# A change to a kernel

A Trainium2 kernel in raw Bass for eight cores. Each change is traced through the code before it is run; then its result is given, and at the end why.

## The inputs

From the reference program:

~~~python
kernel_name = 'mk_lm_tower_d2_tok_ids256_r4_a35104'
~~~

The reference program's inputs, by name, type and shape, before any split over the cores:

~~~text
x: int32 [16, 512]
itok_BS_0_255: int32 [16, 512]
itok_BS_0_511: int32 [16, 512]
itok_BS_0_127: int32 [16, 512]
itok_BS_0_63: int32 [16, 512]
itok_BS_0_3: int32 [16, 512]
L0_tok_E_et: float32 [64, 16]
L0_tok_E_fc: float32 [64, 16]
L0_tok_E_sc: float32 [128, 16]
L0_tok_E_of: float32 [128, 16]
L0_tok_E_tt: float32 [64, 16]
L0_tok_E_rc: float32 [4, 16]
L0_tok_W: float32 [64, 96]
L0_tok_b: float32 [64]
L0_tok_gamma: float32 [64]
L0_tok_beta: float32 [64]
L0_attn_fwd_log_real: float32 [64]
L0_attn_fwd_imag: float32 [64]
L0_attn_fwd_log_Delta: float32 [64]
L0_attn_fwd_B_real: float32 [64, 64]
L0_attn_fwd_B_imag: float32 [64, 64]
L0_attn_fwd_C_real: float32 [64, 64]
L0_attn_fwd_C_imag: float32 [64, 64]
L0_attn_fwd_D: float32 [64]
L0_attn_bwd_log_real: float32 [64]
L0_attn_bwd_imag: float32 [64]
L0_attn_bwd_log_Delta: float32 [64]
L0_attn_bwd_B_real: float32 [64, 64]
L0_attn_bwd_B_imag: float32 [64, 64]
L0_attn_bwd_C_real: float32 [64, 64]
L0_attn_bwd_C_imag: float32 [64, 64]
L0_attn_bwd_D: float32 [64]
L0_ffn_Wq_pk: float32 [64, 512]
L0_ffn_pk_keys: float32 [2, 64, 8, 32]
L0_ffn_Wq: float32 [64, 512]
L0_ffn_keys_table: float32 [32768, 64]
L0_ffn_values_table: float32 [32768, 64]
L0_ffn_Wo: float32 [512, 64]
L1_attn_qkv_w: float32 [64, 192]
L1_attn_qkv_b: float32 [192]
L1_attn_proj_w: float32 [64, 64]
L1_attn_proj_b: float32 [64]
L1_ffn_router_w: float32 [8, 64]
L1_ffn_w1: float32 [8, 64, 64]
L1_ffn_b1: float32 [8, 64]
L1_ffn_w2: float32 [8, 64, 64]
L1_ffn_b2: float32 [8, 64]
~~~

## The kernel

This version passes the check below. Parts that the changes do not touch are left out, as marked.

~~~python
from contextlib import ExitStack
import numpy as np
import concourse.bass as bass
from concourse import mybir
F32 = mybir.dt.float32
F32R = mybir.dt.float32r
F16 = mybir.dt.float16
BF16 = mybir.dt.bfloat16
I32 = mybir.dt.int32
ALU = mybir.AluOpType
ACT = mybir.ActivationFunctionType
AX = mybir.AxisListType
P = 128
CORES = 8
BATCH, S, D = 16, 512, 64
B = BATCH // CORES
TT = S // P
NT = B * TT
# ... lines 19 to 23 left out
EMB = 96
H = 8
DK = 32
NK = 64
JT = NK * NK // P
TOPK = 16
SHIFT = 44.0
CAP = 2 * SHIFT
# ... lines 32 to 38 stand in the diff
TAIL_LOADS = 8
EXPERTS = 8
class Chain:
    def __init__(self, eng, sem, base=0):
        self.eng, self.sem, self.base, self.n = eng, sem, base, 0
    def add(self, ins):
        ins.then_inc(self.sem, 1)
        self.n += 1
        return self.base + self.n
    def after(self, count):
        self.eng.wait_ge(self.sem, count)
    def wait(self):
        self.after(self.base + self.n)
    def link(self, ins):
        self.add(ins)
        self.wait()
def warm_up(nc, k, n, out=7):
    for _ in range(n):
        nc.tensor.matmul(k["bank"][out][:, 0:P], k["ident"][:], k["ident"][:], start=True, stop=True)
def half_table(mem, i):
    tiles, at = slice(i * JT // 2, (i + 1) * JT // 2), slice(splits(i * JT // 2), splits((i + 1) * JT // 2))
    return (mem["table"][:, 0, tiles].rearrange("p (u s) d -> p u s d", s=GROUP)[:, :, 0:SPLIT],
            mem["thigh"][:, 0, at].rearrange("p (u s) d -> p u s d", s=SPLIT),
            mem["tlow"][:, 0, at].rearrange("p (u s) d -> p u s d", s=SPLIT))
def measure(nc, k, ch, g, to):
    norm, V = k["norm"], nc.vector
# ... lines 65 to 71 left out
    at = slice(g * TT, (g + 1) * TT)
    V.tensor_scalar(norm["var"][:, at], norm["mean_var"][:, at, 1], EPS, None, ALU.add).then_inc(norm["measured"], 1)
    ch.link(V.tensor_tensor(to[:, at, :], k["h"][:, at, :], bcast(norm["mean_var"][:, at, 0:1], [P, TT, D]), ALU.subtract))
def deviate(nc, k, act, turn, g):
    norm, at = k["norm"], slice(g * TT, (g + 1) * TT)
    act.wait_ge(norm["measured"], B * turn + g + 1)
    nc.scalar.activation(norm["std"][:, at], norm["var"][:, at], ACT.Sqrt).then_inc(norm["rooted"], 1)
def normalise(nc, k, e, ch, turn, g, to):
    norm, V, at = k["norm"], nc.vector, slice(g * TT, (g + 1) * TT)
    e.wait_ge(norm["rooted"], B * turn + g + 1)
    ch.link(V.reciprocal(norm["scale"][:, at], norm["std"][:, at]))
    return V.tensor_tensor(to[:, at, :], to[:, at, :], bcast(norm["scale"][:, at].unsqueeze(2), [P, TT, D]), ALU.mult)
def bcast(ap, shape):
    return ap.broadcast_to(shape)
def program(nc, io, out):
    with ExitStack() as ctx:
        def sb(name, shape, dt=F32, scope=ctx):
            return scope.enter_context(nc.sbuf_tensor(name, shape, dt))
        bank = [ctx.enter_context(nc.psum_tensor(f"bank{i}", [P, 512], F32)) for i in range(8)]
# ... lines 91 to 119 left out
        with ExitStack() as mem:
            k["mem"] = {
                "xt": sb("k_xt", [P, B * S], F32R, scope=mem),
                "keyhigh": sb("k_keyhigh", [P, H, 2 * NK], F32R, scope=mem),
                "keylow": sb("k_keylow", [P, H, 2 * NK], F32R, scope=mem),
# ... lines 125 to 134 left out
                "loaded": [mem.enter_context(nc.semaphore(f"k_table{i}")) for i in range(2)],
            }
            with ExitStack() as ssm:
                k["ssm"] = {
# ... lines 139 to 144 left out
                    "keyw": sb("keyw", [D, H, 2 * NK], scope=ssm),
# ... lines 146 to 154 left out
def front(nc, io, k):
    bank, ssm, mem, h, ident = k["bank"], k["ssm"], k["mem"], k["h"], k["ident"]
    COL, ROWTAB, INW, EMBED, KEYS = bank[0], bank[1], bank[2], bank[3:3 + B], bank[6:8]
    ANGLES = FINE + S // FINE
    POOL_HOT, ACT_HOT = (0, 1), (2, 3)
    with ExitStack() as c:
        def sb(name, shape, dt=F32):
            return c.enter_context(nc.sbuf_tensor(name, shape, dt))
# ... lines 163 to 193 left out
        keys = sb("keys", [DK, 2 * H, NK])
# ... lines 195 to 198 left out
        ones_ready, sums_ready, mean_ready, tern_ready, rowtab_ready, pieced, hot_pool, hot_act, off_ready, z_ready, z_copied = (
            sem(x) for x in ("ones", "sums", "mean", "tern", "rowtab", "pieced", "hotpool", "hotact", "off", "z", "copied"))
        rates, decays, radius, angles, sines, unit, inverse, coeff, g_ready, inw_ready, inw_copied = (
            sem(x) for x in ("rates", "decays", "radius", "angles", "sines", "unit", "inverse", "coeff", "g", "inw", "inwcopied"))
        merged, copied, masks, dve, pch, thigh, blank = (
            sem(x) for x in ("merged", "keycopied", "masks", "dve", "pch", "thigh", "blank"))
# ... lines 205 to 209 left out
        def fine(f):
            return bcast(trig[:, f, :, 0:FINE].unsqueeze(2), SHAPE)
        def coarse(f):
            return bcast(trig[:, f, :, FINE:].unsqueeze(3), SHAPE)
# ... lines 214 to 218 left out
        def _(sp):
# ... lines 220 to 223 left out
            for chn, parts in VOCAB.items():
                for which, first, n in parts:
                    sp.dma_start(ids[first:first + n, chn], bcast(io[f"id{which}"].unsqueeze(0), [n, B, S])).then_inc(ids_in, 16)
            for dst, src in ((wt[EMB:EMB + 1, :], io["w_bias"]), (tab[:], io["tables_t"])):
                sp.dma_start(dst, src).then_inc(tables_in, 16)
            for dst, src in ((ident[:], io["ident"]), (bx[:], io["ssm_b"]), (cx[:], io["ssm_c"]), (dx[:], io["ssm_d"]),
                             (sgn[:], io["sign_half"]), (ssm["gamma_beta"][:], io["gamma_beta"])):
                sp.dma_start(dst, src).then_inc(ssm_in, 16)
            for dst, src in ((wpk[:], io["wq_pk_t"]), (keys[:], io["pk_keys_t"])):
                sp.dma_start(dst, src).then_inc(keys_in, 16)
            for dst, src in ((mem["sel"][:], io["pair_sel"]), (mem["ident16"][:], io["ident16"]), (ssm["wq"][:], io["wq"]),
                             (mem["wo"][0:D], io["wo"]), (selz32[:], io["tile_sel"]), (causal[:], io["causal"])):
                sp.dma_start(dst, src).then_inc(consts_in, 16)
            tail = k["tail"]
            for dst, src in ((ssm["w2in"], "w2"), (tail["vmask"], "half_rows"), (tail["wqk"], "w_qk"),
                             (tail["wv"], "w_v"), (tail["wp"], "w_p"), (tail["hmask"], "head_rows"),
                             (tail["router"], "router_t"), (tail["w1"], "w1")):
                sp.dma_start(dst[:], io[src]).then_inc(tail["loaded"], 16)
# ... lines 242 to 245 left out
        def _(act):
            A = nc.scalar
            act.wait_ge(rates_in, 16)
            A.activation(v(LR), prm[:, :, 0], ACT.Exp).then_inc(rates, 1)
            A.activation(v(DEL), prm[:, :, 2], ACT.Exp).then_inc(rates, 1)
            act.wait_ge(decays, 2)
            A.activation(v(R), v(AD), ACT.Exp).then_inc(radius, 1)
            A.activation(ssm["decay"][:], v(AD), ACT.Exp).then_inc(radius, 1)
            act.wait_ge(ids_in, 7 * 16)
            for i, chn in enumerate(ACT_HOT):
                n = ROWS[chn]
                A.activation(off[0:n, i], ids[0:n, chn].rearrange("p b t -> p (b t)"), ACT.Abs, bias=rowid[0:n, chn:chn + 1],
                             scale=-1.0).then_inc(off_ready, 1)
                act.wait_ge(off_ready, i + 1)
                A.activation(hot[0:n, chn].rearrange("p b t -> p (b t)"), off[0:n, i], ACT.Relu, bias=1.0, scale=-1.0).then_inc(hot_act, 1)
            act.wait_ge(angles, 1)
            A.activation(trig[:].rearrange("p f d n -> p (f d n)"), ang[:].rearrange("p f d n -> p (f d n)"), ACT.Sin).then_inc(sines, 1)
            for b in range(B):
                act.wait_ge(z_ready, b + 1)
                A.activation(h[:, b * TT:(b + 1) * TT, :], EMBED[b][:, 0:TT * D].rearrange("p (t d) -> p t d", t=TT),
# ... lines 266 to 273 stand in the diff
            raw, high, _ = first_table(0)
            A.activation(high, raw, ACT.Copy).then_inc(thigh, 1)
            act.wait_ge(inw_ready, 1)
            A.activation(ssm["inw"][:], INW[0:D, :].rearrange("p (d j s) -> p d j s", d=2, j=2), ACT.Copy).then_inc(inw_copied, 1)
            for b in range(B):
                deviate(nc, k, act, AFFINE, b)
        @block.tensor
        def _(pe):
# ... lines 282 to 303 left out
            for i in range(2 * H):
                last = T_.matmul(KEYS[i // H][0:D, (i % H) * NK:(i % H + 1) * NK], wpk[:, i, :], keys[:, i, :],
# ... lines 306 to 314 left out
        def _(pool):
            G = nc.gpsimd
            ch = Chain(pool, pch)
            def tt(o, a, b, op):
                return ch.add(G.tensor_tensor(o, a, b, op))
            def ts(o, a, s1, s2, op0, op1=None):
                return ch.add(G.tensor_scalar(o, a, s1, s2, op0, op1) if op1 is not None else G.tensor_scalar(o, a, s1, s2, op0))
            G.memset(ones[:], 1.0).then_inc(ones_ready, 1)
            pool.wait_ge(ids_in, 7 * 16)
            for chn in POOL_HOT:
                n = ROWS[chn]
                G.tensor_scalar(hot[0:n, chn].rearrange("p b t -> p (b t)"), ids[0:n, chn].rearrange("p b t -> p (b t)"),
                                rowid[0:n, chn:chn + 1], None, ALU.is_equal).then_inc(hot_pool, 1)
            pool.wait_ge(consts_in, 6 * 16)
            G.tensor_copy(mem["cmask"][:], causal[:]).then_inc(masks, 1)
            pool.wait_ge(blank, 1)
            G.tensor_copy(mem["selz"][0:3 * TT], selz32[:]).then_inc(masks, 1)
            pool.wait_ge(ssm_in, 6 * 16)
            G.tensor_copy(k["identb"][:], ident[:]).then_inc(masks, 1)
            pool.wait_ge(inverse, 1)
# ... lines 335 to 351 left out
            tt(v(CR), v(T0), v(T1), ALU.subtract)
            tt(v(CI), v(T), v(U), ALU.add)
            ch.wait()
            G.tensor_scalar(v(SCI), v(CI), sgn[:, 0:1], None, ALU.mult).then_inc(coeff, 1)
            G.tensor_scalar(v(SCR), v(CR), sgn[:, 0:1], None, ALU.mult).then_inc(coeff, 1)
            outer2 = ids[:, 0:2].bitcast(F32)
            pool.wait_ge(hot_pool, len(POOL_HOT))
            ch.add(G.tensor_tensor(grid(outer2[:, 0]), coarse(0), fine(1), ALU.mult))
            ch.link(G.tensor_tensor(grid(outer2[:, 1]), coarse(1), fine(0), ALU.mult))
            ch.add(G.tensor_tensor(ssm["sin"][:], outer2[:, 0], outer2[:, 1], ALU.add))
            raw, high, low = first_table(0)
            pool.wait_ge(thigh, 1)
            ch.add(G.tensor_tensor(low, raw, high.bitcast(F32), ALU.subtract))
        @block.vector
        def _(e):
            ch = Chain(e, dve)
# ... lines 368 to 370 left out
            def tt(o, a, b, op):
                ch.link(V.tensor_tensor(o, a, b, op))
            def ts(o, a, s1, s2, op0, op1=None):
                ch.link(V.tensor_scalar(o, a, s1, s2, op0, op1) if op1 is not None else V.tensor_scalar(o, a, s1, s2, op0))
            def stt(o, a, s1, b, op0, op1):
                ch.link(V.scalar_tensor_tensor(o, a, s1, b, op0, op1))
# ... lines 377 to 384 left out
            ch.link(V.reciprocal(colsum[:, 3:4], colsum[:, 2:3]))
# ... lines 386 to 390 left out
            tt(tern[:], tern[:], wt[0:EMB, :], ALU.subtract)
# ... lines 392 to 398 left out
            tt(v(U), v(T), v(BD), ALU.subtract)
            tt(v(BHI), v(T), v(U), ALU.subtract)
            tt(v(BLO), v(BD), v(BHI), ALU.subtract)
            e.wait_ge(multiples_in, 16)
            many = bcast(multiple[:].unsqueeze(1), [P, 2, ANGLES])
# ... lines 404 to 420 left out
            for i, (src, dst) in enumerate(((rowtab[:], left[:, 0]), (left[:, 0], left[:, 1]), (left[:, 1], None))):
                V.tensor_copy(tabp[:, :, i, :], src).then_inc(pieced, 1)
                e.wait_ge(pieced, 2 * i + 1)
                if dst is not None:
                    V.tensor_tensor(dst, src, tabp[:, :, i, :], ALU.subtract).then_inc(pieced, 1)
# ... lines 426 to 430 left out
            V.reciprocal(v(DEN), v(DEN)).then_inc(inverse, 1)
# ... lines 432 to 435 left out
            V.tensor_tensor(trig[:], trig[:], bcast(norm[:].unsqueeze(1), [P, 2, 2, ANGLES]), ALU.mult).then_inc(unit, 1)
# ... lines 437 to 470 left out
def split_biases(nc, rows, b2, left, low, ch):
    G = nc.gpsimd
# ... lines 473 to 478 left out
def ssm_layer(nc, io, k):
    bank, h, ssm = k["bank"], k["h"], k["ssm"]
    with ExitStack() as c:
        def sb(name, shape, dt=F32):
            return c.enter_context(nc.sbuf_tensor(f"s_{name}", shape, dt))
# ... lines 484 to 490 left out
        both = sb("both", [P, 2, S])
# ... lines 492 to 500 left out
        def _(pe):
# ... lines 502 to 505 left out
            def inputs(g, j):
                pe.wait_ge(xs_ready, g + 1)
                for d in (1, 0):
                    for half in range(2):
                        pe.wait_ge(u_used, g * 4 + 2 * (1 - d) + half + 1)
                        nc.tensor.matmul(bank[1 + 2 * d + half][:], ssm["inw"][:, d, half, :], xs[:, j, :],
# ... lines 512 to 544 left out
        def _(act):
            def copy(g, j):
                act.wait_ge(turned_t, g + 1)
                nc.scalar.activation(xs[:, j, :], bank[0][0:D, :], ACT.Copy).then_inc(xs_ready, 1)
# ... lines 549 to 551 left out
            for half in range(2):
                rows = slice(half * D, (half + 1) * D)
                nc.scalar.activation(mem["keyhigh"][rows], ssm["keyw"][:], ACT.Copy).then_inc(highs, 1)
                nc.scalar.activation(mem["wqhigh"][rows], ssm["wq"][:], ACT.Copy).then_inc(highs, 1)
            raw, high, _ = half_table(mem, 1)
            nc.scalar.activation(high, raw, ACT.Copy).then_inc(highs, 1)
# ... lines 558 to 563 left out
        def _(pool):
            ch = Chain(pool, weights)
            tail = k["tail"]
            pool.wait_ge(tail["loaded"], TAIL_LOADS * 16)
            ch.add(nc.gpsimd.tensor_tensor(tail["w2"][:], bcast(ssm["w2in"][:].unsqueeze(2), [P, EXPERTS // 2, 2, D]),
                                           bcast(tail["vmask"][:].unsqueeze(1).unsqueeze(3), [P, EXPERTS // 2, 2, D]), ALU.mult))
            for g in range(B):
# ... lines 571 to 573 left out
                for half, table in enumerate(("cos", "sin")):
                    nc.gpsimd.tensor_tensor(back[:, g, 1, half, :], state[:, g, 1, :], along(table, 1), ALU.mult).then_inc(backed, 1)
            mem = k["mem"]
            raw, high, low = half_table(mem, 1)
            pool.wait_ge(highs, 5)
            for low, raw, high in ((mem["keylow"][0:D], ssm["keyw"][:], mem["keyhigh"][0:D]),
                                   (mem["wqlow"][0:D], ssm["wq"][:], mem["wqhigh"][0:D]), (low, raw, high)):
                ch.add(nc.gpsimd.tensor_tensor(low, raw, high.bitcast(F32), ALU.subtract))
        @block.vector
        def _(e):
            V = nc.vector
            ch = Chain(e, dve)
            e.sem_inc(u_used, 4)
            V.tensor_tensor(pair[:], k["ident"][:, 0:D], k["ident"][:, D:P], ALU.add).then_inc(pair_ready, 1)
            for g in range(B):
                for d in (1, 0):
                    for half, table in enumerate(("cos", "sin")):
                        e.wait_ge(u_ready, 4 * g + 2 * (1 - d) + half + 1)
                        if g and d and half == 0:
                            e.wait_ge(sums, g)
                        V.tensor_tensor(part[:, d, half, :], bank[1 + 2 * d + half][:], along(table, d),
# ... lines 595 to 598 left out
                V.tensor_tensor_scan(state[:, g, 0, :], bcast(ssm["decay"][:, 0:1], [P, S]), turned[:, 0, :], 0.0,
                                     ALU.mult, ALU.add).then_inc(scanned, 1)
                e.wait_ge(sums, g + 1)
                V.tensor_tensor_scan(state[:, g, 1, ::-1], bcast(ssm["decay"][:, 1:2], [P, S]), turned[:, 1, ::-1], 0.0,
                                     ALU.mult, ALU.add).then_inc(scanned, 1)
                e.wait_ge(scanned, 2 * g + 1)
                for half, table in enumerate(("cos", "sin")):
                    V.tensor_tensor(back[:, g, 0, half, :], state[:, g, 0, :], along(table, 0), ALU.mult).then_inc(backed_v, 1)
# ... lines 607 to 614 left out
def candidates():
    runs, at, a = [], 0, 0
    while a < TOPK:
        n = TOPK // (a + 1)
        m = sum(1 for x in range(a, TOPK) if TOPK // (x + 1) == n)
# ... lines 620 to 623 left out
def split(jp):
    return jp % GROUP < SPLIT
def splits(upto):
    return upto // GROUP * SPLIT + min(upto % GROUP, SPLIT)
def memory_turns(nc, io, k, t):
    bank, h, ident = k["bank"], k["h"], k["ident"]
    Z = bank[0:4]
    KV, SC, X, Y = bank[4:8]
    SC16, Y16 = SC[:].bitcast(F16), Y[:].bitcast(BF16)
    RUNS, NCAND = candidates()
    CANDS = len(RUNS) + 1
    N = H * B
    QUADS = JT // 4
    PER_TURN = splits(JT)
# ... lines 638 to 644 stand in the diff
        def sb(name, shape, dt=F32):
            return c.enter_context(nc.sbuf_tensor(f"k_{name}", shape, dt))
        def sem(name):
            return c.enter_context(nc.semaphore(f"k_{name}"))
        table, thigh, tlow, sel, ident16 = t["table"], t["thigh"], t["tlow"], t["sel"], t["ident16"]
        cmask, selz, identb = t["cmask"], t["selz"], k["identb"]
        halves = sb("halves", [P, TT, 5, 2, NK // 2], F16)
        pieces = sb("pieces", [P, 2, 4, S], F16)
        ew = sb("ew", [P, 4, S])
# ... lines 654 to 660 stand in the diff
        cand = sb("cand", [P, TT, NCAND])
# ... lines 662 to 669 stand in the diff
        zleft = sb("zleft", [P, 2, TT])
        zp = sb("zp", [P, 2, P // TT, TT], BF16)
        zr = sb("zr", [P, P], BF16)
        ks = sb("ks", [P, 2, S])
        qs = sb("qs", [P, B, S])
        vp = sb("vp", [P, TT, D])
        pr = sb("pr", [P, 2, S])
        pt = sb("pt", [P, S])
        peak = sb("peak", [P, TT])
# ... lines 679 to 685 stand in the diff
        block = c.enter_context(nc.Block())
        def VP(m):
            return Y if m < N - 1 else X
        def order(m, it):
            return it if m < N - 1 else TT - 1 - it
        def places(m, it):
            if m < N - 1:
                return X, Y, Y, pr[:, it % 2], pt[:]
            return Z[it], (KV, SC)[it % 2], (X, Y)[it % 2], ew[:, it], wt[:, it]
# ... lines 695 to 698 left out
        def high_ready(eng, g):
            n, jp = tile_at(g)
            on_vector = len([x for x in VECTOR_HIGH if x < jp])
            if jp in VECTOR_HIGH:
                eng.wait_ge(s["vhigh"], n * len(VECTOR_HIGH) + on_vector + 1)
            else:
                eng.wait_ge(s["whigh"], n * (PER_TURN - len(VECTOR_HIGH)) + splits(jp) - on_vector + 1)
        def table_split_before(hd, jp):
            return (hd - 1) * QUADS + jp // 4
        def table_parts(hd, q):
            at = slice(splits(4 * q), splits(4 * q + 4))
# ... lines 710 to 712 left out
        def _(sp):
# ... lines 714 to 717 left out
        @block.gpsimd
        def _(pool):
            G = nc.gpsimd
            def combine(n):
                pool.wait_ge(s["ranked"], 2 * TT * (n + 1))
                G.tensor_tensor(under[:], best[:], bcast(best[:, :, :, 0:1], [P, 2, TT, TOPK]), ALU.subtract).then_inc(s["cands"], 1)
                pool.wait_ge(s["cands"], CANDS * n + 1)
                for a, m, cnt, at in RUNS:
# ... lines 726 to 740 stand in the diff
        def _(pe):
            T = nc.tensor
            def scores(n, i):
                x, low, b = i // 2, i % 2, n % B
                if n and i == 0:
                    pe.wait_ge(s["pieces"], 2 * n)
                to, at = SC[:, x * P:(x + 1) * P], slice(b * S + x * P, b * S + (x + 1) * P)
                if low:
                    last = T.matmul(to, t["xt"][:, at], t["keylow"][:, n // B, :], start=False, stop=True)
                else:
                    T.matmul(to, t["xt"][:, at], t["keyhigh"][:, n // B, :], start=True, stop=False)
                if i == 2 * TT - 1:
# ... lines 753 to 759 stand in the diff
                    for x in range(TT):
                        at = bb * S + x * P
                        last = T.transpose(SC16[:, at:at + P], halves[:, x, 2 * r + bb:2 * r + bb + 2].rearrange("p b q k -> p (b q k)"), ident16[:])
                last.then_inc(s["abturned"], 1)
            def pair_scores(g):
                n, jp = tile_at(g)
                if jp % (JT // 2) == 0:
                    pe.wait_ge(s["pieces"], 2 * n + 2 * jp // JT + 1)
# ... lines 768 to 771 left out
            def product(g, part):
# ... lines 773 to 789 left out
                elif part == 1 and split(jp):
                    T.matmul(KV[:], tlow[:, hd % 2, at, :], whigh[:, r, :], start=False, stop=False)
                elif part == 2 and split(jp):
                    pe.wait_ge(s["wlow"], split_before(g) + 1)
                    T.matmul(KV[:], thigh[:, hd % 2, at, :], wlow[:, r, :], start=False, stop=end).then_inc(s["product"], 1)
            def query(n):
# ... lines 796 to 798 left out
                at = slice(b * S, (b + 1) * S)
# ... lines 800 to 802 left out
            def zinv_row(m):
                pe.wait_ge(s["zpieces"], m + 1)
                if m:
                    pe.wait_ge(s["added"], 4 * m)
                T.transpose(Y16[:, 0:P], zp[:, m % 2].rearrange("p a t -> p (a t)"), identb[:]).then_inc(s["zrow"], 1)
# ... lines 808 to 823 left out
            def sim(m, it):
# ... lines 825 to 830 left out
                to = places(m, it)[0]
                if 0 < 4 * m + i and m < N - 1:
                    pe.wait_ge(s["prob"], 4 * m + i)
                if it:
                    T.matmul(to[:, 0:w - P], qs[:, b, it * P:w], ks[:, hd % 2, 0:w - P], start=True, stop=True)
                T.matmul(to[:, w - P:w], qs[:, b, it * P:w], ks[:, hd % 2, w - P:w], start=True, stop=False)
                T.matmul(to[:, w - P:w], identb[:], cmask[:], start=False, stop=True).then_inc(s["sim"], 1)
            def prob_turn(m, it):
                i = order(m, it)
                _, to, _, prob, _ = places(m, it)
# ... lines 841 to 843 left out
                elif it == 0:
# ... lines 845 to 848 left out
                for x in range(it + 1):
                    last = T.transpose(to[:, x * P:(x + 1) * P], prob[:, x * P:(x + 1) * P], ident[:])
                last.then_inc(s["probt"], 1)
            def att_out(m, it, x):
                i = order(m, it)
                _, _, to, _, turned = places(m, it)
# ... lines 855 to 860 left out
                last = T.matmul(to[:, 0:D], turned[:, x * P:(x + 1) * P], vp[:, x, :], start=(x == 0), stop=(x == it))
                if x == it:
                    last.then_inc(s["attout"], 1)
            for b in range(B):
                for x in range(TT):
                    last = T.transpose(Z[b][0:D, x * P:(x + 1) * P], k["normal"][:, b * TT + x, :], ident[:])
                last.then_inc(s["xturned"], 1)
            pe.wait_ge(s["xlow"], 1)
            for i in range(2 * TT):
                scores(0, i)
            warm_up(nc, k, 37)
            pe.wait_ge(s["xlow"], B)
# ... lines 873 to 876 left out
            for i in range(2 * TT):
                scores(1, i)
            for n in range(N):
                m, ahead = n - 1, n + 1 < N
                for jp in range(JT):
# ... lines 882 to 897 left out
                    for i in range(4):
                        if SCORES_AT <= jp < SCORES_AT + 2 and n + 2 < N:
                            scores(n + 2, 4 * (jp - SCORES_AT) + i)
# ... lines 901 to 924 left out
                    for x in range(it + 2):
                        att_out(N - 1, it + 1, x)
            att_out(N - 1, 0, 0)
            warm_up(nc, k, 8, out=4)
        @block.scalar
        def _(act):
            A = nc.scalar
# ... lines 932 to 939 stand in the diff
            def high(n):
# ... lines 941 to 948 stand in the diff
            def exps(g):
                act.wait_ge(s["zready"], g + 1)
                if g >= 4:
                    act.wait_ge(s["weight"], g - 3)
                A.activation(ew[:, g % 4, :], Z[g % 4][:], ACT.Exp).then_inc(s["exp"], 1)
            def high_weights(g):
                act.wait_ge(s["weight"], g + 1)
                A.activation(whigh[:, g % RING, :], wt[:, g % RING, :], ACT.Copy).then_inc(s["whigh"], 1)
            def copy_query(n):
                act.wait_ge(s["qready"], n // B // 2 * B + n % B + 1)
                A.activation(qs[:, n % B, :], X[:], ACT.Copy, scale=D ** -0.5).then_inc(s["qcopy"], 1)
            def copy_kv(m):
# ... lines 961 to 963 left out
                A.activation(kvs[:], KV[:], ACT.Copy).then_inc(s["kvcopy"], 1)
            def zr_copy(m):
                act.wait_ge(s["zrow"], m + 1)
                A.activation(zr[:], Y16[:, 0:P], ACT.Copy).then_inc(s["zrcopy"], 1)
            def att_exp(m, it):
# ... lines 969 to 971 left out
                sims, _, _, prob, _ = places(m, it)
                if 4 * m + i > 1 and m < N - 1:
                    act.wait_ge(s["probt"], 4 * m + max(i - 1, 0))
                A.activation(prob[:, 0:w], sims[:, 0:w], ACT.Exp, bias=peak[:, it:it + 1],
                             accum_out=rsum[:, it:it + 1]).then_inc(s["prob"], 1)
            def att_copy(m, it):
# ... lines 978 to 980 left out
                _, probt, _, _, turned = places(m, it)
                if 4 * m + i and m < N - 1:
                    act.wait_ge(s["attout"], 4 * m + i)
                A.activation(turned[:, 0:w], probt[:, 0:w], ACT.Copy).then_inc(s["ptcopy"], 1)
            for b in range(B):
                act.wait_ge(s["xturned"], b + 1)
                A.activation(t["xt"][0:D, b * S:(b + 1) * S], Z[b][0:D, :], ACT.Copy).then_inc(s["xhigh"], 1)
# ... lines 988 to 995 left out
            for n in range(N):
                m, ahead = n - 1, n + 1 < N
                for jp in range(JT):
# ... lines 999 to 1022 left out
                    if split(jp) and jp not in VECTOR_HIGH:
# ... lines 1024 to 1034 left out
        def _(e):
            V = nc.vector
            ch = Chain(e, s["dve"])
            def table_high(hd, q):
                raw, high, _ = table_parts(hd, q)
# ... lines 1040 to 1044 left out
            def table_low(hd, q):
                raw, high, low = table_parts(hd, q)
                e.wait_ge(s["thigh"], (hd - 1) * QUADS + q + 1)
                V.tensor_tensor(low, raw, high.bitcast(F32), ALU.subtract).then_inc(s["tlow"], 1)
            done = {}
            def rank_top(n, x):
                if x == 0:
                    e.wait_ge(s["sscopy"], n + 1)
# ... lines 1053 to 1063 stand in the diff
                    V.max(best[:, a, x, 8:16], rest[:, x, a, :]).then_inc(s["ranked"], 1)
            def select_top(n, x):
                if x == 0:
                    e.wait_ge(s["cands"], CANDS * (n + 1))
                    if n:
                        e.wait_ge(s["tops"], n)
                done["ftop", x] = ch.add(V.max(final[:, x, 0:8], cand[:, x, :]))
            def select_drop(n, x):
                ch.after(done["ftop", x])
# ... lines 1073 to 1135 stand in the diff
                    e.wait_ge(s["product"], g - RING + 1)
                V.scalar_tensor_tensor(wt[:, g % RING, :], Z[g % 4][:], -SHIFT, ew[:, g % 4, :], ALU.is_ge,
                                       ALU.mult).then_inc(s["weight"], 1)
            def high_weights(g):
                e.wait_ge(s["weight"], g + 1)
                V.tensor_copy(whigh[:, g % RING, :], wt[:, g % RING, :]).then_inc(s["vhigh"], 1)
            def scale_keys(m):
                e.wait_ge(s["kvcopy"], m + 1)
                e.wait_ge(s["zbcast"], m + 1)
                rows = slice(m // B % 2 * D, (m // B % 2 + 1) * D)
                V.tensor_tensor(ks[rows, m // B % 2, :], Y[rows, :], kvs[D:P, :], ALU.mult).then_inc(s["kready"], 1)
            def scale_values(m):
                e.wait_ge(s["vproj"], m + 1)
                V.tensor_tensor(vp[:], VP(m)[:, 0:TT * D].rearrange("p (t d) -> p t d", t=TT),
                                bcast(zi[:, m % 2, :].unsqueeze(2), [P, TT, D]), ALU.mult).then_inc(s["vready"], 1)
# ... lines 1151 to 1155 left out
            def att_add(m, it):
                i = order(m, it)
                e.wait_ge(s["prob"], 4 * m + i + 1)
                ch.add(V.reciprocal(rinv[:, it:it + 1], rsum[:, it:it + 1]))
                e.wait_ge(s["attout"], 4 * m + i + 1)
                ch.wait()
                at = h[:, m % B * TT + it, :]
                V.scalar_tensor_tensor(at, places(m, it)[2][:, 0:D], rinv[:, it:it + 1], at, ALU.mult, ALU.add).then_inc(s["added"], 1)
# ... lines 1164 to 1175 stand in the diff
            for b in range(B):
                at = slice(b * S, (b + 1) * S)
                e.wait_ge(s["xhigh"], b + 1)
                V.tensor_tensor(t["xt"][D:P, at], Z[b][0:D, :], t["xt"][0:D, at].bitcast(F32), ALU.subtract).then_inc(s["xlow"], 1)
            for at in sorted(STEPS):
                for step, i in STEPS[at]:
                    step(0, i)
            weights(0)
            for n in range(N):
                m, ahead = n - 1, n + 1 < N
                for jp in range(JT):
# ... lines 1187 to 1196 left out
                    if ahead:
                        for step, i in STEPS.get(jp, ()):
# ... lines 1199 to 1207 left out
                    if jp in VECTOR_HIGH:
# ... lines 1209 to 1220 left out
def window_attention(nc, io, k):
    bank, h, ident = k["bank"], k["h"], k["ident"]
# ... lines 1223 to 1225 left out
    with ExitStack() as c:
        def sb(name, shape, dt=F32):
            return c.enter_context(nc.sbuf_tensor(f"w_{name}", shape, dt))
# ... lines 1229 to 1242 left out
        low = sb("low", [P, 2, H, W])
# ... lines 1244 to 1247 left out
        ones, turned, xs_ready, qk_ready, q_ready, k_ready, kblk_ready, v_ready, vblk_ready, scored, \
            lowered, exped, pturned, pt_ready, o_ready, o_scaled, oturned, ot_ready, projected, added, dve = (
                sem(x) for x in ("ones", "turned", "xs", "qk", "q", "k", "kblk", "v", "vblk", "scored",
                                 "lowered", "exped", "pturned", "pt", "o", "oscaled", "oturned", "ot", "proj", "added",
# ... lines 1252 to 1256 left out
        def _(sp):
            sp.dma_start(b2[:], io["b2"]).then_inc(b2_in, 16)
        @block.tensor
        def _(pe):
# ... lines 1261 to 1280 left out
            def scores(g, j, x):
# ... lines 1282 to 1284 left out
                pe.wait_ge(lowered, 4 * g + x + 1)
                last = T.matmul((S0, S1)[x % 2][:], q[:, j, x, :], kblk[:, j, x].rearrange("p h t -> p (h t)"), start=True, stop=True)
                last.then_inc(scored, 1)
            def turn_probs(g, x):
                pe.wait_ge(exped, 4 * g + x + 3)
                pe.wait_ge(pt_ready, 4 * g + x + 1)
                for pair in range(H // 2):
                    s = slice(pair * P, (pair + 1) * P)
# ... lines 1293 to 1358 left out
        def _(act):
            A = nc.scalar
            def copy_in(g):
                act.wait_ge(turned, g + 1)
                A.activation(xs2[0:D, g], bcast(XT[0:D, :].rearrange("p (w t) -> p w t", w=NW).unsqueeze(2), [D, NW, 2, W]),
                             ACT.Copy).then_inc(xs_ready, 1)
            def copy_qk(g, j):
# ... lines 1366 to 1370 left out
                for a in range(2):
                    A.activation(kk[a * D:(a + 1) * D], v[D:P, :, a, :], ACT.Copy).then_inc(k_ready, 1)
# ... lines 1373 to 1375 left out
            def exp(g, x):
                act.wait_ge(lowered, 4 * g + x + 3)
                A.activation(ex[:, x % 2, :], low[:, x % 2].rearrange("p h t -> p (h t)"), ACT.Exp).then_inc(exped, 1)
            def copy_probs(g, x):
                act.wait_ge(pturned, 4 * g + x + 1)
                A.activation(pt[:, x % 2, :], (PT0, PT1)[x % 2][:], ACT.Copy).then_inc(pt_ready, 1)
            def copy_out(g):
# ... lines 1383 to 1385 left out
                A.activation(raw[:], OUT[g % 2][:], ACT.Copy).then_inc(raw_ready, 1)
            def copy_turned(g):
# ... lines 1388 to 1390 left out
                A.activation(ot[0:D, :], TAIL[0:D, :], ACT.Copy).then_inc(ot_ready, 1)
# ... lines 1392 to 1413 left out
        def _(pool):
            G = nc.gpsimd
            def key_blocks(g, j):
                pool.wait_ge(k_ready, 2 * g + 2)
                for x in range(TT):
                    G.tensor_tensor(kblk[:, j, x], bcast(kk[:, x].unsqueeze(1), [P, H, W]),
                                    bcast(hmask[:].unsqueeze(2), [P, H, W]), ALU.mult).then_inc(kblk_ready, 1)
            for g in range(B):
                G.memset(xs2[D:D + 1, g], 1.0).then_inc(ones, 1)
                pool.wait_ge(ones, g + 1)
            G.memset(q[:], 0.0).then_inc(zeroed, 1)
            pool.wait_ge(zeroed, 1)
            G.memset(ot[D:D + 1, :], 1.0).then_inc(ones, 1)
# ... lines 1427 to 1430 left out
            G.memset(k["tail"]["one"][:], 1.0).then_inc(ones, 1)
            pool.wait_ge(ones, B + 2)
            G.memset(k["tail"]["b2rows"][:], 0.0).then_inc(ones, 1)
# ... lines 1434 to 1436 left out
        def _(e):
            V = nc.vector
            ch = Chain(e, dve)
            def lower(g, x):
# ... lines 1441 to 1444 left out
                V.tensor_tensor(low[:, x % 2], s, bcast(mx[:, x % 2, :].unsqueeze(2), [P, H, W]), ALU.subtract).then_inc(lowered, 1)
            def value_blocks(g, j):
                e.wait_ge(v_ready, g + 1)
                V.tensor_tensor(vblk[:, j, :, :, 0:HD], VAL[g][:].rearrange("p (n a d) -> p n a d", a=2, d=HD),
                                bcast(vmask[:].unsqueeze(1).unsqueeze(3), [P, NW * H // 2, 2, HD]), ALU.mult).then_inc(vblk_ready, 1)
            def scale(g):
# ... lines 1451 to 1455 left out
                V.tensor_tensor(o[:].rearrange("p x (h d) -> p x h d", h=H), out[:, :, :, 0:HD],
                                bcast(rs[:].unsqueeze(3), [P, TT, H, HD]), ALU.mult).then_inc(o_scaled, 1)
            def add(g):
                at = slice(g * TT, (g + 1) * TT)
                e.wait_ge(projected, g + 1)
                V.tensor_tensor(h[:, at, :], h[:, at, :], TAIL[:, 0:TT * D].rearrange("p (x d) -> p x d", x=TT),
                                ALU.add).then_inc(added, 1)
            e.sem_inc(lowered, 2)
# ... lines 1464 to 1487 left out
def experts(nc, k, out):
    bank, h, ident = k["bank"], k["h"], k["ident"]
    XT, LG, HID, OUT = bank[0:2], bank[2], bank[3:5], bank[5:7]
    E, PAIRS = EXPERTS, EXPERTS // 2
    with ExitStack() as c:
        def sb(name, shape, dt=F32):
            return c.enter_context(nc.sbuf_tensor(f"e_{name}", shape, dt))
# ... lines 1495 to 1500 left out
        low = sb("low", [P, NT, E])
# ... lines 1502 to 1504 left out
        top = sb("top", [P, NT, 8])
        rest = sb("rest", [P, NT, E])
# ... lines 1507 to 1510 left out
        stored, ones, turned, xs_ready, routed, lowered, exped, hid_ready, gelued, out_ready, out_used, \
            summed, added, dve, skipped = (
                sem(x) for x in ("stored", "ones", "turned", "xs", "routed", "lowered", "exped", "hid",
# ... lines 1514 to 1518 left out
        def _(sp):
            to = out.rearrange("(t p) d -> p t d", p=P)
            for g in range(B):
                sp.wait_ge(added, g + 1)
                sp.dma_start(to[:, rows(g), :], h[:, rows(g), :]).then_inc(stored, 16)
            sp.wait_ge(stored, 16 * B)
        @block.tensor
        def _(pe):
# ... lines 1527 to 1569 left out
        def _(act):
            A = nc.scalar
            for g in range(B):
                act.wait_ge(turned, g + 1)
                A.activation(xs[0:D, g, :], XT[g][0:D, :], ACT.Copy).then_inc(xs_ready, 1)
            act.wait_ge(lowered, 1)
            A.activation(ex[:], low[:], ACT.Exp).then_inc(exped, 1)
            for i in range(B * PAIRS):
                act.wait_ge(hid_ready, i + 1)
                A.activation(hid[:, i // PAIRS, i % PAIRS, :], HID[i % 2][:], ACT.Gelu).then_inc(gelued, 1)
        @block.gpsimd
        def _(pool):
            G = nc.gpsimd
            G.memset(xs[D:D + 1], 1.0).then_inc(ones, 1)
            pool.wait_ge(ones, 1)
            G.tensor_tensor(h[:], h[:], k["normal"][:], ALU.add).then_inc(skipped, 1)
        @block.vector
        def _(e):
            V = nc.vector
            ch = Chain(e, dve)
            def choose():
                scores = LG[:, 0:NT * E].rearrange("p (x e) -> p x e", x=NT)
                e.wait_ge(routed, B)
                ch.link(V.tensor_reduce(mx[:], scores, AX.X, ALU.max))
                V.tensor_tensor(low[:], scores, bcast(mx[:].unsqueeze(2), [P, NT, E]), ALU.subtract).then_inc(lowered, 1)
# ... lines 1595 to 1610 left out
            def weigh(x):
# ... lines 1612 to 1614 left out
                V.tensor_tensor(weighed[:, x % 2], OUT[x % 2][:].rearrange("p (e d) -> p e d", e=E),
                                bcast(comb[:, x, :].unsqueeze(2), [P, E, D]), ALU.mult).then_inc(out_used, 1)
# ... lines 1617 to 1649 left out
    ssm = [{n: f[f"L0_attn_{d}_{n}"] for n in ("log_real", "imag", "log_Delta", "B_real", "B_imag", "C_real", "C_imag", "D")}
           for d in ("fwd", "bwd")]
# ... lines 1652 to 1703 left out
~~~

## The check

Each version is built for the chip and then run in the instruction-level simulator with its race detector on. The run must end, and the outputs must be finite and agree with the reference within bounds. A version can fail by a data race, a semaphore race, a deadlock, NaN or inf, wrong values, a read of memory that it has not written, or a refusal by the build. The simulator fills memory that was never written with NaN and refuses most reads of bytes that still belong to an earlier tile.

## Change 1, to the kernel above

~~~diff
--- before.py
+++ after.py
@@ -32,7 +32,7 @@
 AHEAD = 3
 LAG = 4
 RING = 6
-GROUP, SPLIT = 8, 7
+GROUP, SPLIT = 4, 3
 W = 64
 HD = D // H
 FINE = 32
@@ -266,8 +266,8 @@
                              ACT.Copy).then_inc(z_copied, 1)
             act.wait_ge(merged, 1)
             for half in range(2):
-                A.activation(ssm["keyw"][:, :, half * NK:(half + 1) * NK],
-                             KEYS[half][0:D, :].rearrange("p (h n) -> p h n", h=H), ACT.Copy).then_inc(copied, 1)
+                A.activation(ssm["keyw"][:].rearrange("p h (b a n) -> p h b a n", b=2, a=2)[:, :, :, half, :],
+                             KEYS[half][0:D, :].rearrange("p (h b n) -> p h b n", h=H, b=2), ACT.Copy).then_inc(copied, 1)
             for b in range(B):
                 deviate(nc, k, act, EMBEDDING, b)
             act.wait_ge(mem["loaded"][0], 16)
@@ -638,7 +638,7 @@
     PARTS = QUADS // B
     PART_AT = ((11, 13), (19, 25), (26, 27), (29, 30))
     SCORES_AT = 28
-    VECTOR_HIGH = (17, 25, 29)
+    VECTOR_HIGH = ()
     ATT = [dict(sim=9 + 4 * it, peak=10 + 4 * it, exp=12 + 4 * it, turn=13 + 4 * it, copy=14 + 4 * it, out=15 + 4 * it,
                 add=16 + 4 * it) for it in range(TT)]
     with ExitStack() as c:
@@ -654,7 +654,7 @@
         wt = sb("w", [P, RING, S])
         whigh = sb("whigh", [P, RING, S], F32R)
         wlow = sb("wlow", [P, RING, S], F32R)
-        ss = sb("ss", [P, TT, 2, NK])
+        ss = sb("ss", [P, TT, 2, 2, NK // 2])
         rest = sb("rest", [P, TT, 2, NK])
         best = sb("best", [P, 2, TT, TOPK])
         under = sb("under", [P, 2, TT, TOPK])
@@ -662,8 +662,8 @@
         crest = sb("crest", [P, TT, NCAND])
         final = sb("final", [P, TT, TOPK])
         junk = sb("junk", [P, 2, TT, TOPK])
-        sm = sb("sm", [P, 2, TT])
-        ab = sb("ab", [P, TT, 5, NK // 2])
+        sm = sb("sm", [P, TT])
+        shift = sb("shift", [P, TT, 2, 2])
         zsum = sb("zsum", [P, TT])
         zi = sb("zi", [P, 2, TT])
         kvs = sb("kvs", [P, S])
@@ -679,7 +679,7 @@
         rsum = sb("rsum", [P, TT])
         rinv = sb("rinv", [P, TT])
         s = {x: sem(x) for x in (
-            "xturned", "xhigh", "xlow", "zpieces", "scores", "sscopy", "ranked", "cands", "offsets",
+            "xturned", "xhigh", "xlow", "zpieces", "zinv", "finals", "pool", "scores", "sscopy", "ranked", "cands", "offsets",
             "tops", "zexp", "abready", "abturned", "hi", "lo", "pieces", "zready", "exp", "weight", "whigh", "vhigh", "wlow", "thigh",
             "tlow", "product", "kvcopy", "qready", "qcopy", "zrow", "zrcopy", "zbcast", "kready", "vproj", "vready",
             "sim", "peaked", "prob", "probt", "ptcopy", "attout", "added", "dve")}
@@ -726,15 +726,42 @@
                     o = cand[:, :, at:at + m * cnt].rearrange("p t (m c) -> p t m c", m=m)
                     G.tensor_tensor(o, bcast(under[:, 0, :, a:a + m].unsqueeze(3), [P, TT, m, cnt]),
                                     bcast(under[:, 1, :, 0:cnt].unsqueeze(2), [P, TT, m, cnt]), ALU.add).then_inc(s["cands"], 1)
+            pch = Chain(pool, s["pool"])
+            def offsets(n):
+                pool.wait_ge(s["finals"], TT * (n + 1))
+                pch.link(G.tensor_scalar(sm[:], final[:, :, TOPK - 1], -(1.0 + 2.0 ** -20), 2.0 ** -16, ALU.mult, ALU.add))
+                if n:
+                    pool.wait_ge(s["abready"], n)
+                    pool.wait_ge(s["zexp"], n)
+                G.tensor_scalar(shift[:, :, :, 1], bcast(sm[:].unsqueeze(2), [P, TT, 2]), CAP, -SHIFT, ALU.min, ALU.add).then_inc(s["offsets"], 1)
+                pool.wait_ge(s["offsets"], n + 1)
+                G.tensor_tensor(junk[:, 0], final[:], bcast(shift[:, :, 0, 1:2], [P, TT, TOPK]), ALU.add).then_inc(s["tops"], 1)
+            def inverse_pieces(n):
+                j = n % 2
+                pool.wait_ge(s["zinv"], n + 1)
+                if n >= 2:
+                    pool.wait_ge(s["zrow"], n - 1)
+                pch.link(G.tensor_copy(zp[:, j, 0], zi[:, j, :]))
+                pch.link(G.tensor_tensor(zleft[:, 0], zi[:, j, :], zp[:, j, 0], ALU.subtract))
+                pch.link(G.tensor_copy(zp[:, j, 1], zleft[:, 0]))
+                pch.link(G.tensor_tensor(zleft[:, 1], zleft[:, 0], zp[:, j, 1], ALU.subtract))
+                G.tensor_copy(zp[:, j, 2], zleft[:, 1]).then_inc(s["zpieces"], 1)
             def low_weights(g):
                 high_ready(pool, g)
                 r = g % RING
                 G.tensor_tensor(wlow[:, r, :], wt[:, r, :], whigh[:, r, :].bitcast(F32), ALU.subtract).then_inc(s["wlow"], 1)
             combine(0)
+            offsets(0)
+            inverse_pieces(0)
             for n in range(N):
                 for jp in range(JT):
-                    if jp == 9 and n + 1 < N:
-                        combine(n + 1)
+                    if n + 1 < N:
+                        if jp == 9:
+                            combine(n + 1)
+                        if jp == 19:
+                            offsets(n + 1)
+                        if jp == 27:
+                            inverse_pieces(n + 1)
                     if split(jp):
                         low_weights(n * JT + jp)
         @block.tensor
@@ -753,7 +780,7 @@
                     last.then_inc(s["scores"], 1)
             def turn_pieces(n, r):
                 if r == 0:
-                    pe.wait_ge(s["lo"], n + 1)
+                    pe.wait_ge(s["lo"], 2 * n + 2)
                 else:
                     pe.wait_ge(s["pieces"], 2 * n + 1)
                 for bb in range(2):
@@ -932,8 +959,8 @@
             def copy_scores(n):
                 act.wait_ge(s["scores"], n + 1)
                 if n:
-                    act.wait_ge(s["abready"], n)
-                A.activation(ss[:].rearrange("p t a k -> p (t a k)"), SC[:], ACT.Copy).then_inc(s["sscopy"], 1)
+                    act.wait_ge(s["ranked"], 2 * TT * n)
+                A.activation(ss[:].rearrange("p t b a k -> p (t b a k)"), SC[:], ACT.Copy).then_inc(s["sscopy"], 1)
             def sums(n):
                 act.wait_ge(s["tops"], n + 1)
                 A.activation(junk[:, 1], junk[:, 0], ACT.Exp).then_inc(s["zexp"], 1)
@@ -941,8 +968,9 @@
                 act.wait_ge(s["abready"], n + 1)
                 if n:
                     act.wait_ge(s["abturned"], 2 * n)
-                A.activation(halves[:].rearrange("p t b q k -> p (t b) q k")[:, :, 0, :],
-                             ab[:].rearrange("p t b k -> p (t b) k"), ACT.Copy).then_inc(s["hi"], 1)
+                src = SC[:].rearrange("p (t b k) -> p t b k", t=TT, b=4)
+                A.activation(halves[:, :, 0:4, 0, :], src, ACT.Copy).then_inc(s["hi"], 1)
+                A.activation(halves[:, :, 4, 0, :], src[:, :, 0, :], ACT.Copy).then_inc(s["hi"], 1)
             def copy_pieces(n, r):
                 act.wait_ge(s["abturned"], 2 * n + r + 1)
                 A.activation(pieces[:, n % 2, 2 * r:2 * r + 2, :].rearrange("p b t -> p (b t)"), SC16, ACT.Copy).then_inc(s["pieces"], 1)
@@ -1053,11 +1081,11 @@
                     if n:
                         e.wait_ge(s["cands"], CANDS * n)
                 for a in range(2):
-                    done["top", x] = ch.add(V.max(best[:, a, x, 0:8], ss[:, x, a, :]))
+                    done["top", x] = ch.add(V.max(best[:, a, x, 0:8], ss[:, x, :, a, :]))
             def rank_drop(n, x):
                 ch.after(done["top", x])
                 for a in range(2):
-                    done["drop", x] = ch.add(V.match_replace(rest[:, x, a, :], best[:, a, x, 0:8], ss[:, x, a, :], -3e38))
+                    done["drop", x] = ch.add(V.match_replace(rest[:, x, a, :].rearrange("p (b k) -> p b k", b=2), best[:, a, x, 0:8], ss[:, x, :, a, :], -3e38))
             def rank_next(n, x):
                 ch.after(done["drop", x])
                 for a in range(2):
@@ -1073,63 +1101,30 @@
                 done["fdrop", x] = ch.add(V.match_replace(crest[:, x, :], final[:, x, 0:8], cand[:, x, :], -3e38))
             def select_next(n, x):
                 ch.after(done["fdrop", x])
-                done["final"] = ch.add(V.max(final[:, x, 8:16], crest[:, x, :]))
-            def offset(n, _):
-                ch.after(done["final"])
-                done["sm"] = ch.add(V.tensor_scalar(sm[:, 0, :], final[:, :, TOPK - 1], -(1.0 + 2.0 ** -20), 2.0 ** -16,
-                                                    ALU.mult, ALU.add))
-            def offset_cap(n, _):
-                ch.after(done["sm"])
-                V.tensor_scalar(sm[:, 1, :], sm[:, 0, :], CAP, -SHIFT, ALU.min, ALU.add).then_inc(s["offsets"], 1)
-            def shift_tops(n, _):
-                e.wait_ge(s["offsets"], n + 1)
-                V.tensor_tensor(junk[:, 0], final[:], bcast(sm[:, 1, :].unsqueeze(2), [P, TT, TOPK]),
-                                ALU.add).then_inc(s["tops"], 1)
+                V.max(final[:, x, 8:16], crest[:, x, :]).then_inc(s["finals"], 1)
             def sum_tops(n, _):
                 e.wait_ge(s["zexp"], n + 1)
                 done["zsum"] = ch.add(V.tensor_reduce(zsum[:], junk[:, 1], AX.X, ALU.add))
-            def lowered(n, i):
-                k2 = NK // 2
-                if i == 0:
+            def lowered(n, a):
+                if a == 0:
                     e.wait_ge(s["ranked"], 2 * TT * (n + 1))
-                    if n:
-                        e.wait_ge(s["hi"], n)
-                a, out, src = ((0, ab[:, :, 0:3:2, :], ss[:, :, 0, :]), (0, ab[:, :, 4:5, :], ss[:, :, 0, 0:k2]),
-                               (1, ab[:, :, 1:4:2, :], ss[:, :, 1, :]))[i]
-                m = out.shape[2]
-                done["ab"] = ch.add(V.tensor_tensor(out, src.rearrange("p t (b k) -> p t b k", b=m),
-                                                    bcast(best[:, a, :, 0:1].unsqueeze(3), [P, TT, m, k2]), ALU.subtract))
-            def shifted(n, _):
+                to = SC[:].rearrange("p (t b a k) -> p t b a k", t=TT, b=2, a=2)[:, :, :, a, :]
+                done["ab"] = ch.add(V.tensor_tensor(to, to, bcast(best[:, a, :, 0:1].unsqueeze(3), [P, TT, 2, NK // 2]), ALU.subtract))
+            def bounded(n, _):
                 ch.after(done["ab"])
                 e.wait_ge(s["offsets"], n + 1)
-                done["ab"] = ch.add(V.tensor_tensor(ab[:, :, 1:4:2, :], ab[:, :, 1:4:2, :],
-                                                    bcast(sm[:, 1, :].unsqueeze(2).unsqueeze(3), [P, TT, 2, NK // 2]), ALU.add))
-            def bounded(n, _):
-                ch.after(done["ab"])
-                V.tensor_scalar(ab[:], ab[:], -30000.0, None, ALU.max).then_inc(s["abready"], 1)
-            def zinv(n, i):
-                j = n % 2
-                if i == 0:
-                    ch.after(done["zsum"])
-                else:
-                    ch.after(done["z"])
-                if i == 0:
-                    done["z"] = ch.add(V.reciprocal(zi[:, j, :], zsum[:]))
-                elif i == 1:
-                    done["z"] = ch.add(V.tensor_copy(zp[:, j, 0], zi[:, j, :]))
-                elif i == 2:
-                    done["z"] = ch.add(V.tensor_tensor(zleft[:, 0], zi[:, j, :], zp[:, j, 0], ALU.subtract))
-                elif i == 3:
-                    done["z"] = ch.add(V.tensor_copy(zp[:, j, 1], zleft[:, 0]))
-                elif i == 4:
-                    done["z"] = ch.add(V.tensor_tensor(zleft[:, 1], zleft[:, 0], zp[:, j, 1], ALU.subtract))
-                else:
-                    V.tensor_copy(zp[:, j, 2], zleft[:, 1]).then_inc(s["zpieces"], 1)
-            def low(n, _):
-                e.wait_ge(s["hi"], n + 1)
-                v = halves[:].rearrange("p t b q k -> p (t b) q k")
-                V.tensor_tensor(v[:, :, 1, :], ab[:].rearrange("p t b k -> p (t b) k"), v[:, :, 0, :],
-                                ALU.subtract).then_inc(s["lo"], 1)
+                to = SC[:].rearrange("p (n k) -> p n k", k=NK // 2)
+                V.scalar_tensor_tensor(to, to, -30000.0,
+                                       bcast(shift[:].rearrange("p t b a -> p (t b a)").unsqueeze(2), [P, 4 * TT, NK // 2]),
+                                       ALU.max, ALU.add).then_inc(s["abready"], 1)
+            def low(n, i):
+                e.wait_ge(s["hi"], 2 * n + i + 1)
+                at, src = ((slice(0, 4), slice(0, 4)), (slice(4, 5), slice(0, 1)))[i]
+                V.tensor_tensor(halves[:, :, at, 1, :], SC[:].rearrange("p (t b k) -> p t b k", t=TT, b=4)[:, :, src, :],
+                                halves[:, :, at, 0, :], ALU.subtract).then_inc(s["lo"], 1)
+            def inverse(n, _):
+                ch.after(done["zsum"])
+                V.reciprocal(zi[:, n % 2, :], zsum[:]).then_inc(s["zinv"], 1)
             def weights(g):
                 e.wait_ge(s["exp"], g + 1)
                 if g >= RING:
@@ -1164,12 +1159,12 @@
             STEPS = {0: [(rank_top, 0), (rank_top, 1)], 1: [(rank_top, 2)], 2: [(rank_top, 3), (rank_drop, 0)],
                      3: [(rank_drop, 1)], 4: [(rank_drop, 2), (rank_next, 0)], 5: [(rank_drop, 3)],
                      6: [(rank_next, 1), (rank_next, 2)], 7: [(rank_next, 3)],
-                     8: [(lowered, 0)], 9: [(lowered, 1)], 10: [(lowered, 2)],
+                     9: [(lowered, 0)], 10: [(lowered, 1)],
                      12: [(select_top, 0), (select_top, 1)], 13: [(select_top, 2), (select_top, 3)],
                      14: [(select_drop, 0), (select_drop, 1)], 15: [(select_drop, 2), (select_drop, 3)],
                      16: [(select_next, 0), (select_next, 1)], 17: [(select_next, 2), (select_next, 3)],
-                     18: [(offset, 0)], 19: [(offset_cap, 0)], 20: [(shift_tops, 0), (shifted, 0)], 21: [(bounded, 0)], 23: [(low, 0)], 24: [(sum_tops, 0)]}
-            STEPS |= {25 + i: [(zinv, i)] for i in range(6)}
+                     21: [(bounded, 0)], 23: [(low, 0), (low, 1)], 24: [(sum_tops, 0)], 25: [(inverse, 0)]}
+            ch.link(V.memset(shift[:], 0.0))
             for half in range(2):
                 ch.add(V.memset(ks[half * D:(half + 1) * D, 1 - half, :], 0.0))
             ch.link(V.memset(zp[:, :, 3:, :], 0.0))
~~~

### Trace

1. Hunks in order.
 - `GROUP, SPLIT` goes from 8, 7 to 4, 3.
 - `keyw` columns are laid out (b, a, n) instead of (a, b, n).
 - `VECTOR_HIGH` becomes empty.
 - `ss` becomes [P, TT, 2, 2, 32]. `ab` is dropped, `sm` shrinks and `shift` [P, TT, 2, 2] is new.
 - Semaphores `zinv`, `finals` and `pool` are added.
 - GpSimd gains `offsets` and `inverse_pieces`.
 - `turn_pieces` waits `lo` at 2n+2.
 - `copy_scores` waits `ranked`, and `high` issues two ACT reads of SC (bank 5).
 - Vector max and match_replace use strided `ss`. `lowered`, `bounded` and `low` work in SC. `inverse` replaces `zinv`.
 - The STEPS table changes and `shift` gets a memset.

2. Does the split geometry hold? splits(32) = 8*3 = 24 and splits(16) = 12. `half_table(mem, 1)` takes tiles 16..31 as 4 groups of 4 with 3 kept, and split slots 12..23 as 4 groups of 3, so the shapes match. `table_parts` takes splits(4q)..splits(4q+4), always 3 slots. Its raw side is left out. `high_ready` at jp = 17 waits `whigh` for n*24 + 13: tiles 0..16 hold 13 split ones, and tile 17 is the next but one only if counting is wrong. Correction: tiles 0..15 hold 12 and tile 16 is the 13th, so splits(17) = 13 and the wait is n*24 + 14, which is tile 17 itself. ACT does every split tile because `jp not in VECTOR_HIGH` is always true. This closes.

3. Key layout. KEYS[half] holds (h, b, n), and the output view `[:, :, :, half, :]` is [D, 8, 2, 32] on both sides. Two copies cover all columns, so the `copied` counts are unchanged. Scores arrive in SC as x*128 + b*64 + a*32 + k, matching `ss` (t b a k). The old `ab` slots were 0, 2 for a=0, then 1, 3 for a=1, and 4 for a=0, b=0. The new slots 0..3 are b0a0, b0a1, b1a0, b1a1, and slot 4 copies `src[:, :, 0, :]`. The meaning is the same.

4. `ss` reuse. Its readers are now only `rank_top` and `rank_drop`. `rank_next` begins with `ch.after(done["drop", x])` and `ranked` gets 8 increments per turn, so the wait at 8n covers all the drops. The in-place write of SC by `lowered` waits `ranked` at 8(n+1), which follows `sscopy`, so the ACT read of SC is over. The strided [P, 2, 32] inputs of max have 64 elements in the same order as the rearranged `rest`. The Trainium skill does not say that max refuses such a pattern.

5. Could PE overwrite SC before it is consumed? `scores(n)` waits `pieces` at 2n, hence both copies of turn n-1. `turn_pieces(n, 0)` waits `lo` at 2n+2, meaning both `low` steps. For n=0 that is 2 and for n=15 it is 32. PE never writes bank 5 between these points in the printed lines.

6. Pool `offsets`. The operands `final`, `sm`, `shift` and `junk` are all SBUF, so the no-PSUM rule is kept. Each x gives one `finals`, so the wait is 4(n+1). `pch.link` completes `sm` before it is read, and `offsets` n+1 is awaited before `shift` is read. For reuse, `abready` n covers the vector's read of `shift`, `zexp` n covers `junk[:, 0]`, and `select_top` waits `tops` n before touching `final`. The a=0 lanes of `shift` come from the linked memset, which precedes every `finals`. No unwritten byte is found.

7. `bounded` computes max(x, -30000) + shift over 16 groups of 32. `shift` flattened (t b a) has 16 entries in SC's order. SC is the only PSUM tensor input. The shift lies near -44..44, so -30044 still fits fp16. The values remain right.

8. `inverse_pieces`. `zi` is awaited through `zinv` n+1. Reuse of zp[j] waits `zrow` n-1, which is `zinv_row(n-2)`. Each split step is linked. The last copy releases `zpieces`. `zp[:, :, 3:]` is still zeroed and linked before the steps that lead to `zinv`. The issue place of `zinv_row` is left out, but turn n-2's attention starts around jp 9 of the same iteration, ahead of jp 27.

9. Is there a deadlock in the prologue? Pool: `combine(0)`, then `offsets(0)` on `finals` 4, then `inverse_pieces(0)` on `zinv` 1. Vector: steps 12..17 give `finals`, step 21 waits `offsets` 1, step 23 waits `hi`, step 24 waits `zexp` and step 25 gives `zinv`. Pool's `tops` needs no vector `abready` at n=0, so no cycle shows. In a middle turn, Pool at jp 19 needs finals from vector jp 17, and vector first blocks on offsets at jp 21. The low weights before 19 need only tiles up to 18.

10. The two `hi` increments. ACT issues `A.activation(halves[:, :, 0:4, 0, :], src, ...)` with hi = 2n+1, then `A.activation(halves[:, :, 4, 0, :], src[:, :, 0, :], ...)` with hi = 2n+2. Both read SC on 128 partitions. Vector `low(n, 0)` waits `e.wait_ge(s["hi"], 2 * n + i + 1)`, which at n=0 is 1, and then reads all of SC. Is the second ACT read ordered against that vector read? The vector does not wait for hi = 2 until `low(n, 1)`, and ACT has no wait between its two activations. In the prologue the vector can be sitting at hi >= 1 when the first copy finishes, so both engines then enter bank 5 together.

11. Do two reads matter? The PSUM page says that any two engines on one bank × quadrant at once collide. It includes ScalarE read against VectorE read, even on disjoint columns, and colliding readers mostly get wrong data. The pair touches the same bank in all four quadrants. The `halves` writes are disjoint (q=0 slot 4 against q=1 slots 0..3), so only the bank is contested. Nothing orders the pair on any turn. Before the change `high` read SBUF `ab`, so this exposure is new.

12. Other SC pairs. `bounded` finishes before ACT's first read through `abready`. `low(n, 1)` follows hi 2n+2. `copy_pieces` follows `abturned`, which follows both `lo`. All of these are ordered. Dropping the 2560-byte `ab` frees space, against 64 bytes for `shift`.

13. Weighing. Layout, values, counts and Pool handoffs close. The one fault met is the unordered ACT and VectorE reads of bank 5 after the first `hi`, first met in the prologue turn. The remaining doubt is whether the check counts two reads of a bank as a conflict. The forecast is a PSUM bank conflict between the second `hi` activation and `low(0, 0)`.

Verdict before the run: it fails with a data race (chance of passing: 42 in 100).

### Result

The version failed with a data race.

~~~text
PsumBankConflict: PSUM bank conflict (core 0): DVE READ(bank5) and the earlier Activation READ(bank5) both use PSUM bank 5, partitions 0-31, and nothing orders them: the earlier instruction is Activation instruction #36 and engine DVE is only synchronized with Activation instructions through #35.
Prior Instruction I-7107 : ACT Activation out=[dt.float16@k_halves_set+256:[[1280, 128], [320, 4], [1, 32]]] in=[dt.float32@bank5_set:[[512, 128], [128, 4], [1, 32]], 0, 1, 0] func=ActivationFunctionType.Copy  update:S[k_hi]++1
Current Instruction I-10152 : DVE TensorTensor wait:S[k_hi]>=1 out=[dt.float16@k_halves_set+32:[[1280, 128], [320, 4], [64, 4], [1, 32]]] in=[dt.float32@bank5_set:[[512, 128], [1, 512]], dt.float16@k_halves_set:[[1280, 128], [320, 4], [64, 4], [1, 32]]] op=AluOpType.subtract  update:S[k_lo]++1
~~~

## Trying a fix

Step 10 found it: I-10152, `low(0, 0)`, waits `k_hi` >= 1, satisfied by Activation instruction #35, while #36 (I-7107, slot 4 of `halves`) still reads bank 5. Both `low` steps need 2n + 2; ACT must keep issuing both copies unblocked.

~~~diff
--- before.py
+++ after.py
@@ -1119,5 +1119,5 @@
                                        ALU.max, ALU.add).then_inc(s["abready"], 1)
             def low(n, i):
-                e.wait_ge(s["hi"], 2 * n + i + 1)
+                e.wait_ge(s["hi"], 2 * n + 2)
                 at, src = ((slice(0, 4), slice(0, 4)), (slice(4, 5), slice(0, 1)))[i]
                 V.tensor_tensor(halves[:, :, at, 1, :], SC[:].rearrange("p (t b k) -> p t b k", t=TT, b=4)[:, :, src, :],
~~~

Both ACT reads of bank 5 now finish before either vector read of it, on every turn. ACT issues the two copies with no wait between them, so 2n + 2 is always reached and no cycle is added. No count or space changes. The printed `lo`, `pieces`, `ranked` and `abready` waits are among those that order the other users of the bank. The remaining risk is a later fault in the GpSimd handoffs or left-out lines that the first one hid. Chance of passing: 86 in 100.

The patched version passed the check.

The run confirms that waiting for both copies removes the conflict and hides no second fault that the check can see; the patched version was not run on a chip. The patch cures the fault and gives up only the overlap of `low(n, 0)` with the second copy. "ACT must keep issuing both copies unblocked" is too strong: ACT's second copy could instead wait for `lo` at 2n + 1, with the old `hi` waits kept.

## Why change 1 failed

The rule comes from the message and from the Trainium skill on PSUM: two engines on one bank and quadrant at once collide, two reads included. ScalarE read with VectorE read was measured to raise the error and mostly return wrong data, so a chip would be harmed whenever the two overlap. Before the change both `high` and `low` read `ab` in SBUF, where one `hi` wait sufficed. This kernel on a chip: not run.

The trace in hindsight. The forecast was right. Steps 10 and 11 decided it and hold. The result settles the doubt of step 13: the check does count two unordered reads of one bank as a conflict. The patched version also bears out the closings on layout, counts, in-place writes and the Pool handoffs, as far as the simulator tests them. Step 2's first reading, a wait of `n*24 + 13`, was corrected inside the step to n*24 + 14. Steps 2 and 8 leaned partly on left-out lines, the raw side of `table_parts` and the issue place of `zinv_row`.

To carry over. When one ScalarE copy out of a PSUM bank is split in two and VectorE reads the same bank and quadrant, check that a wait orders the VectorE read against each of the two copies, before or after it, even if its data needs only the first: two reads of one bank and quadrant also collide.
